# A change to a kernel

A Trainium2 kernel in raw Bass. Each change is traced through the code before it is run; then its result is given, and at the end why.

## The inputs

From the reference program:

~~~python
kernel_name = 'mk_early_fusion_embed_d1_tok_img1024_r4_1e73f5'
~~~

The reference program's inputs, by name, type and shape:

~~~text
x: float32 [8, 64, 256, 4]
x_txt: int32 [8, 128]
L0_tok_Wq_w: float32 [64, 64]
L0_tok_Wq_b: float32 [64]
L0_tok_Wk_w: float32 [64, 64]
L0_tok_Wk_b: float32 [64]
L0_tok_Wv_w: float32 [64, 64]
L0_tok_Wv_b: float32 [64]
L0_tok_w_bias: float32 [256, 256]
L0_tok_out_w: float32 [256, 256]
L0_tok_out_b: float32 [256]
L0_tok_ln_g: float32 [256]
L0_tok_ln_b: float32 [256]
L0_tok_local_mask: bool [256, 256]
L0_txt_emb: float32 [8000, 256]
L0_txt_Wq: float32 [4, 256, 256]
L0_txt_Wk: float32 [4, 256, 256]
L0_txt_Wv: float32 [4, 256, 256]
L0_txt_Wc: float32 [4, 256, 256]
L0_txt_W1: float32 [4, 256, 1024]
L0_txt_b1: float32 [4, 1024]
L0_txt_W2: float32 [4, 1024, 256]
L0_txt_b2: float32 [4, 256]
L0_txt_g1: float32 [4, 256]
L0_txt_be1: float32 [4, 256]
L0_txt_g2: float32 [4, 256]
L0_txt_be2: float32 [4, 256]
L0_attn_attention_mask: int32 [4, 1024]
L0_attn_Wq: float32 [256, 256]
L0_attn_bq: float32 [256]
L0_attn_Wqa: float32 [256, 256]
L0_attn_bqa: float32 [256]
L0_attn_Wk: float32 [256, 256]
L0_attn_bk: float32 [256]
L0_attn_Wka: float32 [256, 256]
L0_attn_bka: float32 [256]
L0_attn_Wv: float32 [256, 256]
L0_attn_bv: float32 [256]
L0_attn_gamma: float32 [256]
L0_attn_beta: float32 [256]
L0_ffn_w_g: float32 [256, 8]
L0_ffn_c_fc: float32 [8, 256, 1024]
L0_ffn_c_proj: float32 [8, 1024, 256]
~~~

## The kernel

This version passes the check below. Parts that the changes do not touch are left out, as marked.

~~~python
import concourse.bass as bass
from concourse import mybir
from contextlib import ExitStack
F32 = mybir.dt.float32
I32 = mybir.dt.int32
U32 = mybir.dt.uint32
U8 = mybir.dt.uint8
BF16 = mybir.dt.bfloat16
F32R = mybir.dt.float32r
ACT = mybir.ActivationFunctionType
ALU = mybir.AluOpType
AX = mybir.AxisListType
P = 128
B, F, L_TOK, HT = 8, 64, 256, 4
D = 256
DC = D // P
L_TXT = 128
VOCAB, H, KD, M, LAYERS = 8000, 16, 16, 1024, 4
MC = M // P
TPB = (L_TOK + L_TXT) // P
NT = B * TPB
E, TOPK = 8, 2
# ... lines 23 to 30 left out
START = 64
C_ID, C_TRI, C_STRI, C_ONE = 0, 128, 256, 384
C_EO, C_INV, C_IOTA, C_E960, C_NHALF = 512, 514, 517, 525, 533
C_TRASH = 534
C_PE = C_TRASH + TOPK * NT
C_ME, C_SC, C_EOQ = C_PE + D, C_PE + D + 2, C_PE + D + 4
C_BASE, C_SPARE, C_ROWID = C_EOQ + 2, C_EOQ + 2 + TOPK * E, C_EOQ + 2 + TOPK * E + 15
C_ALL = C_ROWID + NT
# ... lines 39 to 43 left out
    def link(self, ins):
        self.n += 1
        ins.then_inc(self.sem, 1)
        self.eng.wait_ge(self.sem, self.base + self.n)
    def end(self, per):
        assert self.n == per, self.n
def program(nc, a, out):
    with ExitStack() as ctx:
        def sb(name, shape, dt=F32):
            return ctx.enter_context(nc.sbuf_tensor(name, shape, dt))
# ... lines 54 to 59 left out
        K = sb("consts", [P, C_ALL])
        ident = K[:, C_ID:C_ID + P]
        tri = K[:, C_TRI:C_TRI + P]
        stri = K[:, C_STRI:C_STRI + P]
        ones = K[:, C_ONE:C_ONE + P]
        Hs = sb("hidden", [P, NT, D])
        ps = ctx.enter_context(nc.psum_tensor("banks", [P, 8, 512], F32))
        s = dict(nc=nc, a=a, out=out, sem=sem, K=K, ident=ident, tri=tri, stri=stri, ones=ones, Hs=Hs, ps=ps)
# ... lines 68 to 81 left out
        with blk:
            @blk.sync
            def _(sp):
                sp.dma_start(K[:], a["const"]).then_inc(k_ld, 16)
# ... lines 86 to 104 left out
        cut, at = {}, 0
# ... lines 106 to 117 left out
        s["txt_w"] = [dict(qkv=shared(txt_mem, f"w_qkv{p}", [P, DC, 3, D], F32), wc=shared(txt_mem, f"w_c{p}", [P, DC, D], F32), w1=shared(txt_mem, f"w_1{p}", [P, DC, M], F32),
                           w2=shared(txt_mem, f"w_2{p}", [P, MC, D], F32), vec=shared(txt_mem, f"w_vec{p}", [P, 5, D], F32), b1=shared(txt_mem, f"w_b1{p}", [P, MC], F32)) for p in range(2)]
        for f, made in built:
            if f is mid_phase:
                txt_mem.close()
                s["expert_w"] = dict(WS=shared(expert_mem, "w_raw", [P, 2, DC * M], F32),
                                     FC=[shared(expert_mem, f"w_fc_{x}0", [P, DC, M], F32R) for x in ("hi", "lo")],
                                     PJ=[shared(expert_mem, f"w_proj_{x}0", [P, MC, D], F32R) for x in ("hi", "lo")])
# ... lines 126 to 131 left out
def Hst(Hs, tile, c=None):
    x = Hs[:, bass.ds(tile, 1), :].rearrange("p o d -> p (o d)")
    return x if c is None else x[:, c * P:(c + 1) * P]
def load_text_layer(sp, s, lay, p):
# ... lines 136 to 138 left out
    for i, n in enumerate(("Wq", "Wk", "Wv")):
        sp.dma_start(w["qkv"][:, :, i, :], at(n)[bass.ds(lay, 1)].rearrange("o (c p) n -> p (o c) n", p=P)).then_inc(done, 16)
# ... lines 141 to 161 left out
def tok_phase(s, made):
# ... lines 163 to 169 left out
    nc, a, K, ident, Hs, ps, sb = s["nc"], s["a"], s["K"], s["ident"], s["Hs"], s["ps"], s["sb"]
# ... lines 171 to 193 left out
    with blk:
# ... lines 195 to 215 left out
        def _(pool):
# ... lines 217 to 219 left out
            for b in range(B):
                pool.indirect_dma_start(out=Hs[:, b * TPB + 2, :], out_offset=None, in_=a["L0_txt_emb"],
                                        in_offset=bass.IndirectOffsetOnAxis(ap=ids[:, b:b + 1], axis=0)).then_inc(txt["sw_emb"], 16)
            for t in range(B):
                pool.wait_ge(g["tvar_done"], START + t + 1)
                nc.gpsimd.tensor_tensor(out=RS[:, t % 2, :], in0=VE[:, t % 2, :], in1=K[:, C_NHALF:C_NHALF + 1].to_broadcast([P, 2]), op=ALU.pow).then_inc(g["trstd_done"], 1)
        @blk.tensor
        def _(pe):
# ... lines 228 to 242 left out
            def y_columns(t, tt):
                pe.wait_ge(g["y_done"], START + 2 * t + tt + 1)
                pe.wait_ge(g["yt_done"], START + 2 * t + tt)
                for c in range(DC):
                    last = nc.tensor.transpose(ps[:, 6, c * P:(c + 1) * P], Y[:, tt, c * P:(c + 1) * P], ident)
                last.then_inc(g["yt_tr"], 1)
            def out_project(t, tt):
                pe.wait_ge(g["yt_done"], START + 2 * t + tt + 1)
                pe.wait_ge(g["tz_scaled"], START + 2 * t + tt)
                for c in range(DC):
                    last = nc.tensor.matmul(ps[:, 7, 0:D], YT[:, tt, c, :], ow[:, c, :], start=(c == 0), stop=(c == DC - 1))
                last.then_inc(g["o_done"], 1)
            pe.wait_ge(s["consts_loaded"], 16)
            pe.wait_ge(g["tw_load"], START + 16 * 3)
            for i in range(3):
                last = nc.tensor.transpose(ps[0:F, 0, i * F:(i + 1) * F], wraw[:, i, :], ident[0:F, 0:F])
            last.then_inc(g["tw_tr"], 1)
            pe.wait_ge(g["tw_exp"], START + 1)
            for sc in range(2):
                for tc in range(2):
                    last = nc.tensor.transpose(ps[:, 4, sc * 256 + tc * P:sc * 256 + (tc + 1) * P], wb[:, tc, sc * P:(sc + 1) * P], ident)
# ... lines 264 to 270 left out
            for t in range(B):
# ... lines 272 to 276 left out
                out_project(t, 0)
                if t + 1 < B:
                    mix(t + 1, 0)
                out_project(t, 1)
# ... lines 281 to 283 left out
        def _(act):
            def exps(t, lt):
                u = t % 2
                if lt == 0:
                    act.wait_ge(g["mix_done"], START + 2 * t - 2)
                    act.wait_ge(g["tz_scaled"], START + 2 * t - 2)
                act.wait_ge(g["proj_done"], START + 2 * t + lt + 1)
                v = ps[:, 2 * lt:2 * lt + 2, :].rearrange("p b (h f) -> p (b h) f", f=256)
                nc.scalar.activation(EK[:, u, lt, D:2 * D].rearrange("p (h f) -> p h f", f=F), v[:, :, F:2 * F], ACT.Exp)
                nc.scalar.activation(EQ[:, u, lt, :].rearrange("p (h f) -> p h f", f=F), v[:, :, 0:F], ACT.Exp, scale=-1.0)
                nc.scalar.activation(XR[:, u, lt, :].rearrange("p (h f) -> p h f", f=F), v[:, :, 3 * F:4 * F], ACT.Copy).then_inc(g["tokact_done"], 1)
            def columns_out(t, tt):
                act.wait_ge(g["yt_tr"], START + 2 * t + tt + 1)
                act.wait_ge(g["o_done"], START + 2 * t + tt - 1)
                nc.scalar.activation(YT[:, tt, :, :].rearrange("p c n -> p (c n)"), ps[:, 6, 0:D], ACT.Copy).then_inc(g["yt_done"], 1)
# ... lines 299 to 302 left out
            for lt in range(2):
                exps(0, lt)
            for t in range(B):
                if t + 1 < B:
                    exps(t + 1, 0)
                    exps(t + 1, 1)
# ... lines 309 to 311 left out
        def _(dve):
# ... lines 313 to 336 left out
            def norm(t, tt):
# ... lines 338 to 342 left out
                ch.link(nc.vector.tensor_scalar(out=z, in0=z, scalar1=MV[:, u, tt, 0:1], scalar2=RS[:, u, tt:tt + 1], op0=ALU.subtract, op1=ALU.mult))
                ch.link(nc.vector.tensor_tensor(out=z, in0=z, in1=gb[:, 0, :], op=ALU.mult))
                nc.vector.tensor_tensor(out=Hst(Hs, t * TPB + tt), in0=z, in1=gb[:, 1, :], op=ALU.add).then_inc(g["tok_out"], 1)
# ... lines 346 to 351 left out
            nc.vector.tensor_copy(WT[0:F, :, 3 * F:], ident[0:F, None, 0:F].to_broadcast([F, HT, F])).then_inc(g["tw_ready"], 1)
# ... lines 353 to 359 left out
            ic.link(nc.vector.tensor_scalar(out=idn[:], in0=idf[:], scalar1=0.0, scalar2=float(VOCAB), op0=ALU.is_lt, op1=ALU.mult))
            ic.link(nc.vector.tensor_tensor(out=idf[:], in0=idf[:], in1=idn[:], op=ALU.add))
            ic.link(nc.vector.tensor_scalar(out=idf[:], in0=idf[:], scalar1=0.0, scalar2=float(VOCAB - 1), op0=ALU.max, op1=ALU.min))
# ... lines 363 to 373 left out
                norm(t - 1, 1)
                residual(t, 1)
            norm(B - 1, 0)
            norm(B - 1, 1)
def txt_phase(s, made):
# ... lines 379 to 385 stand in the diff
        return {n: sem(n) for n in names}
    g = made
    nc, a, K, ident, Hs, ps, sb = s["nc"], s["a"], s["K"], s["ident"], s["Hs"], s["ps"], s["sb"]
    G = 4
    NS = 8
    STEPS = 2 * LAYERS
    W = s["txt_w"]
    identB = sb("ident_bf", [P, P], BF16)
    SEL = sb("shift_rows", [P, DC, P], BF16)
    hT = sb("hT", [P, DC, G * P])
    QT = sb("qT", [P, DC, G * P])
    Q2 = sb("qT_masked", [P, DC, G, 2, P])
    KT = sb("kT", [P, DC, G * P])
    K2 = sb("kT_masked", [P, DC, G, 2, P])
# ... lines 400 to 406 stand in the diff
    T2 = sb("heads_norm", [P, 16, KD])
    OT = sb("heads_outT", [P, DC, P])
    Z = sb("z1", [P, G, D])
    H1B = sb("h1_b2", [P, 2, G, D])
    h1T = sb("h1T", [P, DC, G * P])
    F1T = sb("ff1T", [P, MC, G * P])
    ST = sb("txt_st", [P, 2, G, 6])
    MV = sb("txt_mv", [P, 2, G, 2])
# ... lines 415 to 421 stand in the diff
        return W[(t // 2) % 2]
    def weights_in(eng, t):
        if t % 2 == 0:
            lay = t // 2
            eng.wait_ge(g[f"w_loaded{lay % 2}"], START + 192 * (lay // 2) + 192)
    blk = nc.Block()
    with blk:
# ... lines 429 to 435 left out
        def _(pool):
            pool.memset(NMP[:], 0.0).then_inc(g["ones_set"], 1)
            pool.memset(VA[:, :, :, :, KD:], 1.0).then_inc(g["ones_set"], 1)
            def rstd1(t, j):
                pool.wait_ge(g["var1_done"], START + G * t + j + 1)
                nc.gpsimd.tensor_tensor(out=RS[:, 0, j:j + 1], in0=VE[:, 0, j:j + 1], in1=K[:, C_NHALF:C_NHALF + 1], op=ALU.pow).then_inc(g["rstd1_done"], 1)
            def add_b2(t, j):
# ... lines 443 to 445 left out
                nc.gpsimd.tensor_tensor(out=H1B[:, t % 2, j, :], in0=Z[:, j, :], in1=w_of(t)["vec"][:, 0, :], op=ALU.add).then_inc(g["h1b_done"], 1)
            def rstd2(t, j):
# ... lines 448 to 450 left out
                nc.gpsimd.tensor_tensor(out=RS[:, 1, j:j + 1], in0=VE[:, 1, j:j + 1], in1=K[:, C_NHALF:C_NHALF + 1], op=ALU.pow).then_inc(g["rstd2_done"], 1)
            for t in range(STEPS):
# ... lines 453 to 464 left out
                add_b2(t, 3)
            for j in range(G):
                rstd2(STEPS - 1, j)
        @blk.tensor
        def _(pe):
# ... lines 470 to 480 stand in the diff
                    weights_in(pe, t)
                pe.wait_ge(g["ht_done"], START + G * t + j + 1)
                pe.wait_ge(g["v_done"], START + G * t + j - 1)
# ... lines 484 to 535 stand in the diff
                pe.wait_ge(g["heads_done"], START + G * t + j + 1)
                pe.wait_ge(g["h1t_done"], START + G * t + j)
                for c in range(DC):
                    last = nc.tensor.matmul(ps[:, BE, 0:D], OT[:, c, :], w_of(t)["wc"][:, c, :], start=(c == 0), stop=(c == DC - 1))
                last.then_inc(g["wc_mm"], 1)
            def h1_columns(t, j):
                pe.wait_ge(g["h1_done"], START + G * t + j + 1)
                for c in range(DC):
                    last = nc.tensor.transpose(ps[:, BE, D + c * P:D + (c + 1) * P], Z[:, j, c * P:(c + 1) * P], ident)
                last.then_inc(g["h1_tr"], 1)
# ... lines 546 to 551 stand in the diff
                    pe.wait_ge(g["ff1_done"], START + MC * t + m - 1)
                for c in range(DC):
                    last = nc.tensor.matmul(ps[:, BD[m % 2], :], w_of(t)["w1"][:, c, m * P:(m + 1) * P], h1T[:, c, :], start=(c == 0), stop=(c == DC - 1))
                last.then_inc(g["ff1_mm"], 1)
            def down(t, j, part):
                if t < 0:
                    return
                if part == 0:
                    pe.wait_ge(g["ff1_done"], START + MC * t + MC)
                    if j >= 2:
                        pe.wait_ge(g["z2_done"], START + G * t + j - 1)
                for m in range(4 * part, 4 * part + 4):
                    last = nc.tensor.matmul(ps[:, BD[j % 2], 0:D], F1T[:, m, j * P:(j + 1) * P], w_of(t)["w2"][:, m, :], start=(m == 0), stop=(m == MC - 1))
                if part == 1:
                    last.then_inc(g["ff2_mm"], 1)
            pe.wait_ge(g["emb_ready"], START + 1)
            pe.wait_ge(g["aids_ready"], START + 1 + DC)
            pe.wait_ge(g["ones_set"], START + 2)
            for j in range(G):
# ... lines 571 to 653 stand in the diff
                down(STEPS - 1, j, 0)
                down(STEPS - 1, j, 1)
        @blk.scalar
# ... lines 657 to 678 stand in the diff
                for x in range(2):
                    act.wait_ge(g["st_mm"], START + 2 * n + x + 1)
                    nc.scalar.activation(PR[:, n % 2, x, :], ps[:, BB + x, :], ACT.Exp).then_inc(g["exp_done"], 1)
            def h1_out(t, j):
                act.wait_ge(g["h1_tr"], START + G * t + j + 1)
                nc.scalar.activation(h1T[:, :, j * P:(j + 1) * P], ps[:, BE, D:2 * D].rearrange("p (c l) -> p c l", c=DC), ACT.Copy).then_inc(g["h1t_done"], 1)
            def relu(t, m):
                if t < 0:
                    return
                act.wait_ge(g["ff1_mm"], START + MC * t + m + 1)
                nc.scalar.activation(F1T[:, m, :], ps[:, BD[m % 2], :], ACT.Relu, bias=w_of(t)["b1"][:, m:m + 1]).then_inc(g["ff1_done"], 1)
            for j in range(G):
                h_out(0, j)
            for j in range(G):
# ... lines 693 to 698 stand in the diff
                    weights_in(act, u)
                relu(u, 0)
                shift_out(t, 0)
                relu(u, 1)
                exps(t, 0)
# ... lines 704 to 706 left out
                exps(t, 1)
                relu(u, 4)
                shift_out(t, 2)
                relu(u, 5)
                exps(t, 2)
                relu(u, 6)
# ... lines 713 to 744 stand in the diff
        def _(dve):
            nc.vector.tensor_copy(identB[:], ident).then_inc(g["aids_ready"], 1)
            for c in range(DC):
                nc.vector.tensor_copy(SEL[:, c, :], K[:, C_SC + c:C_SC + c + 1].to_broadcast([P, P])).then_inc(g["aids_ready"], 1)
            dve.wait_ge(g["ones_set"], START + 2)
            dve.wait_ge(g["sw_emb"], 16 * B)
            hv = Hs[:].rearrange("p (b t) d -> p b t d", t=TPB)[:, :, TPB - 1, :]
            nc.vector.tensor_tensor(out=hv, in0=hv, in1=K[:, None, C_PE:C_PE + D].to_broadcast([P, B, D]), op=ALU.add).then_inc(g["emb_ready"], 1)
            ch = Chain(dve, g["txt_chain"])
# ... lines 754 to 772 stand in the diff
                dve.wait_ge(g["heads_read"], START + G * t + j + 1)
                ch.link(nc.vector.reciprocal(RC[:], T1[:, :, KD]))
                ch.link(nc.vector.tensor_tensor(out=T2[:], in0=T1[:, :, 0:KD], in1=RC[:, :, None].to_broadcast([P, 16, KD]), op=ALU.mult))
                dve.wait_ge(g["wc_mm"], START + G * t + j)
                nc.vector.transpose(OT[:].rearrange("p c l -> p (c l)"), T2[:].rearrange("p a k -> p (a k)")).then_inc(g["heads_done"], 1)
# ... lines 778 to 782 left out
            def norm(z, i, j, ga, be, to, count):
                ch.link(nc.vector.tensor_scalar(out=z, in0=z, scalar1=MV[:, i, j, 0:1], scalar2=RS[:, i, j:j + 1], op0=ALU.subtract, op1=ALU.mult))
                ch.link(nc.vector.tensor_tensor(out=z, in0=z, in1=ga, op=ALU.mult))
                nc.vector.tensor_tensor(out=to, in0=z, in1=be, op=ALU.add).then_inc(g[count], 1)
            def residual1(t, j):
# ... lines 788 to 790 left out
                nc.vector.tensor_tensor(out=Z[:, j, :], in0=ps[:, BE, 0:D], in1=Hst(Hs, tile_of(t, j)), op=ALU.add).then_inc(g["z1_done"], 1)
                dve.wait_ge(g["z1_done"], START + G * t + j + 1)
                stats(Z[:, j, :], 0, j, t, "var1_done")
            def norm1(t, j):
                dve.wait_ge(g["rstd1_done"], START + G * t + j + 1)
                norm(Z[:, j, :], 0, j, w_of(t)["vec"][:, 1, :], w_of(t)["vec"][:, 2, :], Z[:, j, :], "h1_done")
            def residual2(t, j):
                if t < 0:
                    return
                dve.wait_ge(g["ff2_mm"], START + G * t + j + 1)
                dve.wait_ge(g["h1b_done"], START + G * t + j + 1)
                z = H1B[:, t % 2, j, :]
                nc.vector.tensor_tensor(out=z, in0=ps[:, BD[j % 2], 0:D], in1=z, op=ALU.add).then_inc(g["z2_done"], 1)
                dve.wait_ge(g["z2_done"], START + G * t + j + 1)
                stats(z, 1, j, t, "var2_done")
            def norm2(t, j):
                if t < 0:
# ... lines 808 to 853 stand in the diff
                    norm2(STEPS - 1, j - 1)
            norm2(STEPS - 1, G - 1)
GROUPS = ((0, 1), (2, 3), (4, 5), (6,), (7,))
ROW = D + 4
C_TOK, C_IDX, C_W0, C_W1 = D, D + 1, D + 2, D + 3
def mid_phase(s, made):
# ... lines 860 to 869 left out
    nc, a, K, ident, Hs, ps, sb = s["nc"], s["a"], s["K"], s["ident"], s["Hs"], s["ps"], s["sb"]
# ... lines 871 to 875 left out
    SCALE = float(D) ** -0.5
# ... lines 877 to 906 left out
    NM = sb("a_negmax", [P, 2, TPB])
# ... lines 908 to 927 left out
    KEPT = sb("kept", [P, NG, TOPK])
    SL = sb("slots", [P, NG, TOPK])
# ... lines 930 to 948 left out
    with blk:
        @blk.sync
        def _(sp):
# ... lines 952 to 957 left out
            for n in range(NT):
                sp.wait_ge(g["attn_out"], START + n + 1)
                sp.dma_start(s["acc"][n * P:(n + 1) * P, :], Hs[:, n, :]).then_inc(g["acc_filled"], 16)
            sp.wait_ge(g["acc_filled"], START + 16 * (NT + 1))
        @blk.gpsimd
        def _(pool):
            def rstd1(b):
                pool.wait_ge(g["avar_done"], START + b + 1)
                nc.gpsimd.tensor_tensor(out=RS[:, b % 2, :], in0=VE[:, b % 2, :], in1=K[:, C_NHALF:C_NHALF + 1].to_broadcast([P, TPB]), op=ALU.pow).then_inc(g["arstd_done"], 1)
            def rstd3(b):
                pool.wait_ge(g["var3_done"], START + b + 1)
                nc.gpsimd.tensor_tensor(out=RS3[:], in0=VE3[:], in1=K[:, C_NHALF:C_NHALF + 1].to_broadcast([P, TPB]), op=ALU.pow).then_inc(g["rstd3_done"], 1)
# ... lines 970 to 998 left out
        def _(pe):
            pe.wait_ge(g["aw_load"], START + 16 * 13)
            for mc in range(DC):
                for c in range(DC):
                    last = nc.tensor.transpose(ps[:, 0, mc * D + c * P:mc * D + (c + 1) * P], W[:, c, 0, mc * P:(mc + 1) * P], ident)
# ... lines 1004 to 1016 left out
            def u_columns(n):
# ... lines 1018 to 1025 left out
                for c in range(DC):
                    last = nc.tensor.transpose(ps[:, u_bank(n), c * P:(c + 1) * P], U[:, (n // TPB) % 2, n % TPB, c * P:(c + 1) * P], ident)
                last.then_inc(g["u_tr"], 1)
            def project(n):
# ... lines 1030 to 1032 left out
                for i, bank, count in ((0, B_QA[n % 2], "qa_mm"), (1, B_KV, "kv_mm")):
                    if i == 1:
                        pe.wait_ge(g["keys_done"], START + n)
                    nc.tensor.matmul(ps[:, bank, :], onesB[0:3, :], ROWS[:, i * 2 * D:(i + 1) * 2 * D], start=True, stop=False)
                    for c in range(DC):
                        last = nc.tensor.matmul(ps[:, bank, :], GT[:, j, c, :], W[:, c, 2 * i:2 * i + 2, :].rearrange("p i n -> p (i n)"), start=False, stop=(c == DC - 1))
                    last.then_inc(g[count], 1)
            def running_sum(n, use, src):
                b, j = n // TPB, n % TPB
                bank = sum_bank(n, use)
                for i in range(j):
                    nc.tensor.matmul(ps[:, bank, 0:D], ones, src[:, i, :], start=(i == 0), stop=False)
                return nc.tensor.matmul(ps[:, bank, 0:D], tri, src[:, j, :], start=(j == 0), stop=True)
# ... lines 1046 to 1060 left out
            def mixed_columns(n):
# ... lines 1062 to 1069 left out
                for c in range(DC):
                    last = nc.tensor.transpose(ps[:, m_bank(n), c * P:(c + 1) * P], Mx[:, n % TPB, c * P:(c + 1) * P], ident)
                last.then_inc(g["m_tr"], 1)
            def key_logits(n):
                j, bank = n % TPB, sum_bank(n, 1)
# ... lines 1075 to 1079 left out
                nc.tensor.matmul(ps[:, bank, 0:D], onesB[0:3, :], ROWS[:, 4 * D:5 * D], start=True, stop=False)
                for c in range(DC):
                    last = nc.tensor.matmul(ps[:, bank, 0:D], MT[:, j, c, :], WKA[:, c, :], start=False, stop=(c == DC - 1))
                last.then_inc(g["klog_mm"], 1)
            def x_columns(n):
# ... lines 1085 to 1092 left out
                for c in range(DC):
                    last = nc.tensor.transpose(ps[:, x_bank(n), c * P:(c + 1) * P], X3[:, n, c * P:(c + 1) * P], ident)
# ... lines 1095 to 1148 left out
        def _(act):
            act.wait_ge(g["wqT_tr"], START + 1)
            nc.scalar.activation(WQT[:].rearrange("p c n -> p (c n)"), ps[:, 0, :], ACT.Copy).then_inc(g["wqT_done"], 1)
            def normed(b):
                u = b % 2
                act.wait_ge(g["shift1_done"], START + b + 1)
                for j in range(TPB):
                    if b >= 2:
                        act.wait_ge(g["u_tr"], START + TPB * (b - 2) + j + 1)
                    nc.scalar.activation(U[:, u, j, :], Hst(Hs, TPB * b + j), ACT.Identity, scale=RS[:, u, j:j + 1], bias=SH[:, u, j:j + 1]).then_inc(g["u_done"], 1)
            def columns_out(n):
                act.wait_ge(g["u_tr"], START + n + 1)
                act.wait_ge(g["kv_mm"], START + n - 2)
                for c in range(DC):
                    last = nc.scalar.activation(GT[:, n % TPB, c, :], ps[:, u_bank(n), c * P:(c + 1) * P], ACT.Identity, scale=COL[:, 0, c:c + 1], bias=COL[:, 1, c:c + 1])
                last.then_inc(g["gt_done"], 1)
            def exp1(n):
# ... lines 1166 to 1168 left out
                nc.scalar.activation(E1[:, j, :], ps[:, B_QA[n % 2], D:2 * D], ACT.Exp, bias=NM[:, 0, j:j + 1], accum_out=SM[:, 0, j:j + 1]).then_inc(g["exp1_done"], 1)
            def kv_out(n):
# ... lines 1171 to 1174 left out
                nc.scalar.activation(KV[:, b % 2, j, :], ps[:, B_KV, :], ACT.Copy, scale=K[:, C_INV + j:C_INV + j + 1]).then_inc(g["keys_done"], 1)
            def mixed_out(n):
                act.wait_ge(g["m_tr"], START + n + 1)
                act.wait_ge(g["klog_mm"], START + n - 2)
                nc.scalar.activation(MT[:, n % TPB, :, :].rearrange("p c n -> p (c n)"), ps[:, m_bank(n), 0:D], ACT.Copy).then_inc(g["mt_done"], 1)
            def exp2(n):
# ... lines 1181 to 1183 left out
                nc.scalar.activation(E2[:, j, :], ps[:, sum_bank(n, 1), 0:D], ACT.Exp, bias=NM[:, 1, j:j + 1], accum_out=SM[:, 1, j:j + 1]).then_inc(g["exp2_done"], 1)
            def x_rows(b):
                act.wait_ge(g["shift3_done"], START + b + 1)
                for j in range(TPB):
                    n = TPB * b + j
                    nc.scalar.activation(X3[:, n, 0:D], Hst(Hs, n), ACT.Identity, scale=RS3[:, j:j + 1], bias=SH3[:, j:j + 1]).then_inc(g["x_done"], 1)
            def x_columns_out(n):
# ... lines 1191 to 1193 left out
                nc.scalar.activation(XT[:, n % TPB, :, :].rearrange("p c n -> p (c n)"), ps[:, x_bank(n), 0:D], ACT.Copy).then_inc(g["rt_done"], 1)
# ... lines 1195 to 1198 left out
            def weight_hi(i):
                x, cols = i // 4, slice((i % 4) * 512, (i % 4) * 512 + 512)
                act.wait_ge(xp[f"ew_loaded{x}"], START + 16)
                nc.scalar.activation(first_w[x][0][:, cols], WS[:, x, cols], ACT.Copy).then_inc(g[("fc0_hi", "pj0_hi")[x]], 1)
# ... lines 1203 to 1242 left out
        def _(dve):
# ... lines 1244 to 1247 left out
            def stats1(b):
# ... lines 1249 to 1251 left out
                for j in range(TPB):
                    last = nc.vector.bn_stats(ST[:, u, j, :], Hst(Hs, TPB * b + j))
# ... lines 1254 to 1263 left out
            def row_max1(n):
# ... lines 1265 to 1267 left out
                nc.vector.tensor_reduce(out=NM[:, 0, j:j + 1], in_=ps[:, B_QA[n % 2], D:2 * D], op=ALU.max, axis=AX.X, negate=True).then_inc(g["max1_done"], 1)
# ... lines 1269 to 1280 left out
            def row_max2(n):
                j = n % TPB
                dve.wait_ge(g["klog_mm"], START + n + 1)
                nc.vector.tensor_reduce(out=NM[:, 1, j:j + 1], in_=ps[:, sum_bank(n, 1), 0:D], op=ALU.max, axis=AX.X, negate=True).then_inc(g["max2_done"], 1)
# ... lines 1285 to 1293 left out
            def add_rows(n):
                dve.wait_ge(g["tm_done"], START + n + 1)
                nc.vector.tensor_tensor(out=Hst(Hs, n), in0=TM[:, n % TPB, :], in1=Hst(Hs, n), op=ALU.add).then_inc(g["attn_out"], 1)
            def stats3(b):
                for j in range(TPB):
                    dve.wait_ge(g["attn_out"], START + TPB * b + j + 1)
                    last = nc.vector.bn_stats(ST3[:, j, :], Hst(Hs, TPB * b + j))
# ... lines 1301 to 1311 left out
            def picks(i):
# ... lines 1313 to 1329 left out
                nc.vector.tensor_tensor(out=GAP[:, 0:nt], in0=TP[:, 1, 0:nt], in1=TP[:, 0, 0:nt], op=ALU.subtract).then_inc(g["gap_done"], 1)
# ... lines 1331 to 1344 left out
            def slots(i):
# ... lines 1346 to 1349 left out
                kept, sl = KEPT[:, 0:nt, :], SL[:, 0:nt, :]
# ... lines 1351 to 1365 left out
                nc.vector.tensor_tensor(out=SI[:, t0:t0 + nt, :], in0=sl, in1=kept, op=ALU.subtract).then_inc(g["slots_done"], 1)
# ... lines 1367 to 1394 left out
            nc.vector.scalar_tensor_tensor(out=ROWS[:], in0=BP[:, 2, :], scalar=ident[0:3, 2:3], in1=ROWS[:], op0=ALU.mult, op1=ALU.add).then_inc(g["bias_rows"], 1)
            shift1(1)
            dve.wait_ge(g["zeros_set"], START + 1)
            nc.vector.tensor_copy(Z0[:, :, C_TOK].bitcast(I32), K[:, C_SPARE:C_SPARE + 15]).then_inc(g["zeros_set"], 1)
# ... lines 1399 to 1443 left out
def expert_phase(s, made):
# ... lines 1445 to 1450 left out
    nc, a, K, ident, Hs, ps, sb = s["nc"], s["a"], s["K"], s["ident"], s["Hs"], s["ps"], s["sb"]
    TH = CTN // 2
    WS = s["expert_w"]["WS"]
    FC = [s["expert_w"]["FC"], [sb(f"w_fc_{x}1", [P, DC, M], F32R) for x in ("hi", "lo")]]
    PJ = [s["expert_w"]["PJ"], [sb(f"w_proj_{x}1", [P, MC, D], F32R) for x in ("hi", "lo")]]
# ... lines 1456 to 1465 left out
    STEPS = 2 * E
    PIECES = 4
    PW = DC * M // PIECES
    def piece(n, i):
        if n % 2 == 1 and (n + 1) // 2 < E:
            x, to, which = (n + 1) // 2, FC, 0
        elif n % 2 == 0 and n >= 2:
            x, to, which = n // 2, PJ, 1
# ... lines 1474 to 1479 left out
    with blk:
# ... lines 1481 to 1519 left out
        def _(pe):
# ... lines 1521 to 1542 left out
            def down(n):
                h, e = n % 2, n // 2
                if e == 0:
                    pe.wait_ge(g["w_split1"], START + 1)
                else:
                    pe.wait_ge(g["pj_lo"], START + PIECES * e)
                pe.wait_ge(g["g_split"], START + n * MC + MC)
                for t in range(TH):
                    pe.wait_ge(g["ye_done"], START + n * TH + (t - 1))
                    for m in range(MC):
                        for x, y in PAIRS:
                            last = nc.tensor.matmul(ps[0:CT, 5 + t % 2, 0:D], GH[x][:, h, m, t * CT:(t + 1) * CT], PJ[e % 2][y][:, m, :],
                                                    start=((m, x, y) == (0, 0, 0)), stop=((m, x) == (MC - 1, 1)))
                    last.then_inc(g["down_mm"], 1)
# ... lines 1557 to 1566 left out
        def _(act):
            def weight_hi(n, i):
# ... lines 1569 to 1578 left out
                nc.scalar.activation(hi, raw, ACT.Copy).then_inc(g[("fc_hi", "pj_hi")[which]], 1)
            for n in range(STEPS):
                h = n % 2
                act.wait_ge(g["down_mm"], START + n * TH - TH)
                for m in range(MC):
# ... lines 1584 to 1587 left out
                    nc.scalar.activation(GH[0][:, h, m, :], G4[:, m % 4, :], ACT.Copy).then_inc(g["g_hi"], 1)
# ... lines 1589 to 1596 left out
        def _(dve):
# ... lines 1598 to 1613 left out
            def columns_out(n):
# ... lines 1615 to 1619 left out
                for c in range(DC):
                    dve.wait_ge(g["xt_hi"], START + 2 * n + (c + 1))
                    nc.vector.tensor_tensor(out=XT[1][:, h, c, :], in0=ps[:, c, 0:HALF], in1=XT[0][:, h, c, :].bitcast(F32), op=ALU.subtract).then_inc(g["xt_done"], 1)
            def weight_lo(n, i):
# ... lines 1624 to 1628 left out
                nc.vector.tensor_tensor(out=lo, in0=raw, in1=hi.bitcast(F32), op=ALU.subtract).then_inc(g[("fc_lo", "pj_lo")[which]], 1)
            def split_gelu(n):
                dve.wait_ge(g["down_mm"], START + n * TH - TH)
                for m in range(MC):
                    dve.wait_ge(g["g_hi"], START + n * MC + m + 1)
                    nc.vector.tensor_tensor(out=GH[1][:, n % 2, m, :], in0=G4[:, m % 4, :], in1=GH[0][:, n % 2, m, :].bitcast(F32), op=ALU.subtract).then_inc(g["g_split"], 1)
# ... lines 1635 to 1698 left out
~~~

## The check

Each version is built for the chip and then run in the instruction-level simulator with its race detector on. The run must end, and the outputs must be finite and agree with the reference within bounds. A version can fail by a data race, a semaphore race, a deadlock, NaN or inf, wrong values, a read of memory that it has not written, or a refusal by the build. The simulator fills memory that was never written with NaN and refuses most reads of bytes that still belong to an earlier tile.

## Change 1, to the kernel above

~~~diff
--- before.py
+++ after.py
@@ -379,7 +379,7 @@
     sem = s["sem"]
     if made is None:
         names = ["ids_loaded", "ids_chain", "ids_ready", "sw_emb", "emb_ready", "w_loaded0", "w_loaded1", "aids_ready", "ones_set",
-                 "h_tr", "ht_done", "qk_mm", "q_done", "k_done", "v_mm", "v_done", "s_mm", "shift_done", "shift_tr", "shiftT_done",
+                 "h_tr", "ht_done", "qk_mm", "q_done", "q2_done", "k_done", "k2_done", "v_mm", "v_done", "s_mm", "shift_done", "shift_tr", "shiftT_done", "strips_mm",
                  "st_mm", "exp_done", "pv_mm", "heads_read", "heads_done", "wc_mm", "z1_done", "var1_done", "rstd1_done", "h1_done", "h1b_done",
                  "h1_tr", "h1t_done", "ff1_mm", "ff1_done", "ff2_mm", "z2_done", "var2_done", "rstd2_done", "txt_out",
                  "txt_chain", "txt_waited"]
@@ -400,7 +400,7 @@
     VA = sb("v_ones", [P, 2, G, H, 2 * KD])
     NM = sb("neg_max", [P, 8])
     NMP = sb("shift_parts", [P, G, 32], BF16)
-    NMT = sb("shiftT", [P, 2, P], BF16)
+    NMT = sb("shiftT", [P, 2, 2, P], BF16)
     PR = sb("probsT", [P, 2, 2, 512])
     T1 = sb("heads_raw", [P, 16, 32])
     RC = sb("recip", [P, 16])
@@ -415,7 +415,7 @@
     VE = sb("txt_ve", [P, 2, G])
     RS = sb("txt_rs", [P, 2, G])
     BA, BB, BC, BE, BD = 0, 2, 4, 5, (6, 7)
-    BV = (BD[0], BA + 1)
+    BV = (BA, BA + 1)
     def tile_of(t, j):
         return (t % 2) * (G * TPB) + j * TPB + 2
     def w_of(t):
@@ -470,11 +470,11 @@
             def h_columns(t, j):
                 if t >= 2:
                     pe.wait_ge(g["txt_out"], START + G * (t - 2) + j + 1)
-                    if j == 0:
-                        pe.wait_ge(g["z2_done"], START + G * (t - 2) + G)
-                pe.wait_ge(g["ht_done"], START + G * t + j)
+                    if j < 2:
+                        pe.wait_ge(g["z2_done"], START + G * (t - 2) + 3 + j)
+                pe.wait_ge(g["ht_done"], START + G * t + j - 1)
                 for c in range(DC):
-                    last = nc.tensor.transpose(ps[:, BD[1], c * P:(c + 1) * P], Hst(Hs, tile_of(t, j), c), ident)
+                    last = nc.tensor.transpose(ps[:, BD[j % 2], c * P:(c + 1) * P], Hst(Hs, tile_of(t, j), c), ident)
                 last.then_inc(g["h_tr"], 1)
             def v_rows(t, j):
                 if j == 0:
@@ -484,52 +484,84 @@
                 for c in range(DC):
                     last = nc.tensor.matmul(ps[:, BV[j % 2], 0:D], hT[:, c, j * P:(j + 1) * P], w_of(t)["qkv"][:, c, 2, :], start=(c == 0), stop=(c == DC - 1))
                 last.then_inc(g["v_mm"], 1)
-            def qk_columns(t, dc):
-                pe.wait_ge(g["v_done"], START + G * t + G)
-                pe.wait_ge(g["ht_done"], START + G * t + G)
-                for i, bank in ((1, BA + dc), (0, BD[dc])):
-                    for c in range(DC):
-                        last = nc.tensor.matmul(ps[:, bank, :], w_of(t)["qkv"][:, c, i, dc * P:(dc + 1) * P], hT[:, c, :], start=(c == 0), stop=(c == DC - 1))
-                    last.then_inc(g["qk_mm"], 1)
-            def scores(t, sl):
-                j, p = sl // 2, sl % 2
+            def k_columns(t, dc):
+                if dc == 0:
+                    pe.wait_ge(g["v_done"], START + G * t + G)
+                    pe.wait_ge(g["ht_done"], START + G * t + G)
+                    if t > 0:
+                        pe.wait_ge(g["exp_done"], START + 2 * NS * t)
+                for c in range(DC):
+                    last = nc.tensor.matmul(ps[:, BB + dc, :], w_of(t)["qkv"][:, c, 1, dc * P:(dc + 1) * P], hT[:, c, :], start=(c == 0), stop=(c == DC - 1))
+                last.then_inc(g["qk_mm"], 1)
+            def q_columns(t, dc):
+                for c in range(DC):
+                    last = nc.tensor.matmul(ps[:, BD[dc], :], w_of(t)["qkv"][:, c, 0, dc * P:(dc + 1) * P], hT[:, c, :], start=(c == 0), stop=(c == DC - 1))
+                last.then_inc(g["qk_mm"], 1)
+            def score(t, sl, i):
+                j, c, r = sl // 2, sl % 2, 32 * i
+                return nc.tensor.matmul(ps[:, BA + i % 2, (i // 2) * 256:(i // 2 + 1) * 256], QT[r:r + 32, c, j * P:(j + 1) * P],
+                                        K2[r:r + 32, c, j, :, :].rearrange("p e l -> p (e l)"), start=True, stop=True)
+            def scores_upper(t, sl):
+                if sl < 2:
+                    pe.wait_ge(g["q_done"], START + 2 * t + sl + 1)
+                    pe.wait_ge(g["k2_done"], START + 2 * t + sl + 1)
+                for i in (2, 3):
+                    last = score(t, sl, i)
                 if sl == 0:
-                    pe.wait_ge(g["q_done"], START + 2 * t + 2)
-                    pe.wait_ge(g["k_done"], START + 2 * t + 2)
-                for c in range(DC):
-                    for x in range(2):
-                        r = 32 * (2 * p + x)
-                        last = nc.tensor.matmul(ps[:, BA + x, c * 256:(c + 1) * 256], QT[r:r + 32, c, j * P:(j + 1) * P],
-                                                K2[r:r + 32, c, j, :, :].rearrange("p e l -> p (e l)"), start=True, stop=True)
+                    last.then_inc(g["strips_mm"], 1)
+            def scores_lower(t, sl):
+                if sl == 0:
+                    pe.wait_ge(g["strips_mm"], START + NS * t + t + 1)
+                for i in (0, 1):
+                    last = score(t, sl, i)
                 last.then_inc(g["s_mm"], 1)
+            def score_by_key(t, sl, i):
+                j, c, r = sl // 2, sl % 2, 32 * i
+                nc.tensor.matmul(ps[:, BB + i % 2, (i // 2) * 256:(i // 2 + 1) * 256], KT[r:r + 32, c, j * P:(j + 1) * P],
+                                 Q2[r:r + 32, c, j, :, :].rearrange("p e l -> p (e l)"), start=True, stop=False)
+            def shift(t, sl, i):
+                c, r = sl % 2, 32 * i
+                return nc.tensor.matmul(ps[:, BB + i % 2, (i // 2) * 256:(i // 2 + 1) * 256], SEL[r:r + 32, c, :],
+                                        NMT[r:r + 32, sl % 2, :, :].rearrange("p e l -> p (e l)"), start=False, stop=True)
             def shift_columns(t, sl):
                 pe.wait_ge(g["shift_done"], START + NS * t + sl + 1)
                 nc.tensor.transpose(ps[:, BA, 0:P // 2].bitcast(BF16), NMP[:].rearrange("p b r -> p (b r)"), identB[:]).then_inc(g["shift_tr"], 1)
-            def scores_by_key(t, sl):
-                j, p, n = sl // 2, sl % 2, NS * t + sl
+            def slot(t, sl):
+                n = NS * t + sl
                 pe.wait_ge(g["shiftT_done"], START + n + 1)
-                for c in range(DC):
-                    for x in range(2):
-                        r = 32 * (2 * p + x)
-                        nc.tensor.matmul(ps[:, BB + x, c * 256:(c + 1) * 256], KT[r:r + 32, c, j * P:(j + 1) * P],
-                                         Q2[r:r + 32, c, j, :, :].rearrange("p e l -> p (e l)"), start=True, stop=False)
-                    for x in range(2):
-                        r = 32 * (2 * p + x)
-                        last = nc.tensor.matmul(ps[:, BB + x, c * 256:(c + 1) * 256], SEL[r:r + 32, c, :],
-                                                NMT[r:r + 32, :, :].rearrange("p e l -> p (e l)"), start=False, stop=True)
-                        if c == DC - 1:
-                            last.then_inc(g["st_mm"], 1)
+                if sl < 2:
+                    pe.wait_ge(g["q2_done"], START + 2 * t + sl + 1)
+                if sl == 0:
+                    pe.wait_ge(g["k2_done"], START + 2 * t + 2)
+                    pe.wait_ge(g["k_done"], START + 2 * t + 2)
+                else:
+                    pe.wait_ge(g["exp_done"], START + 2 * n)
+                for i in (0, 1):
+                    score_by_key(t, sl, i)
+                if sl + 1 < NS:
+                    scores_upper(t, sl + 1)
+                for i in (0, 1):
+                    last = shift(t, sl, i)
+                last.then_inc(g["strips_mm"], 1)
+                if sl > 0:
+                    values(t, sl - 1)
+                pe.wait_ge(g["strips_mm"], START + n + t + 2)
+                if sl + 1 < NS:
+                    scores_lower(t, sl + 1)
+                for i in (2, 3):
+                    score_by_key(t, sl, i)
+                for i in (2, 3):
+                    shift(t, sl, i).then_inc(g["st_mm"], 1)
             def values(t, sl):
-                j, p, n = sl // 2, sl % 2, NS * t + sl
+                j, c, n = sl // 2, sl % 2, NS * t + sl
                 pe.wait_ge(g["heads_read"], START + G * t + j)
                 pe.wait_ge(g["v_done"], START + G * t + j + 1)
                 pe.wait_ge(g["exp_done"], START + 2 * n + 2)
-                for b in range(4):
-                    for x in range(2):
-                        i = 2 * p + x
-                        c, e = b // 2, b % 2
+                for e in range(2):
+                    for i in range(4):
+                        b = 2 * (i // 2) + e
                         to = ps[32 * i:32 * i + 32, BC, c * 256:(c + 1) * 256].rearrange("p (q e l) -> p q e l", e=2, l=32)[:, :, e, :]
-                        last = nc.tensor.matmul(to, VA[:, t % 2, j, c * 8 + 2 * i + e, :], PR[:, n % 2, x, b * P:(b + 1) * P].rearrange("p (q l) -> p q l", l=32),
+                        last = nc.tensor.matmul(to, VA[:, t % 2, j, c * 8 + 2 * i + e, :], PR[:, n % 2, i % 2, b * P:(b + 1) * P].rearrange("p (q l) -> p q l", l=32),
                                                 start=True, stop=True, tile_position=(0, 32 * i))
                 last.then_inc(g["pv_mm"], 1)
             def out_project(t, j):
@@ -546,6 +578,8 @@
             def up(t, m):
                 if t < 0:
                     return
+                if m < 2:
+                    pe.wait_ge(g["q2_done"], START + 2 * (t + 1) + m + 1 if t + 1 < STEPS else START + 2 * STEPS)
                 if m == 0:
                     pe.wait_ge(g["h1t_done"], START + G * t + G)
                 if m >= 2:
@@ -571,83 +605,75 @@
                 h_columns(0, j)
             for j in range(G):
                 v_rows(0, j)
-            for dc in range(DC):
-                qk_columns(0, dc)
-            scores(0, 0)
+            k_columns(0, 0)
+            q_columns(0, 0)
+            k_columns(0, 1)
+            scores_upper(0, 0)
+            q_columns(0, 1)
+            scores_lower(0, 0)
             for t in range(STEPS):
                 u = t - 1
                 up(u, 0)
                 shift_columns(t, 0)
                 up(u, 1)
-                scores_by_key(t, 0)
-                scores(t, 1)
+                slot(t, 0)
                 up(u, 2)
-                values(t, 0)
                 shift_columns(t, 1)
                 up(u, 3)
-                scores_by_key(t, 1)
-                scores(t, 2)
+                slot(t, 1)
                 up(u, 4)
-                values(t, 1)
                 shift_columns(t, 2)
                 up(u, 5)
-                scores_by_key(t, 2)
-                scores(t, 3)
-                out_project(t, 0)
+                slot(t, 2)
                 up(u, 6)
-                values(t, 2)
                 shift_columns(t, 3)
                 up(u, 7)
-                scores_by_key(t, 3)
-                scores(t, 4)
+                slot(t, 3)
+                out_project(t, 0)
                 down(u, 0, 0)
-                values(t, 3)
-                h1_columns(t, 0)
                 shift_columns(t, 4)
                 down(u, 0, 1)
-                scores_by_key(t, 4)
-                scores(t, 5)
+                slot(t, 4)
+                down(u, 1, 0)
+                shift_columns(t, 5)
+                h1_columns(t, 0)
+                down(u, 1, 1)
+                slot(t, 5)
                 out_project(t, 1)
-                down(u, 1, 0)
-                values(t, 4)
-                shift_columns(t, 5)
-                down(u, 1, 1)
-                scores_by_key(t, 5)
-                scores(t, 6)
                 down(u, 2, 0)
-                values(t, 5)
-                h1_columns(t, 1)
                 shift_columns(t, 6)
                 down(u, 2, 1)
-                scores_by_key(t, 6)
-                scores(t, 7)
-                out_project(t, 2)
+                slot(t, 6)
                 down(u, 3, 0)
                 down(u, 3, 1)
-                values(t, 6)
                 more = t + 1 < STEPS
                 shift_columns(t, 7)
+                h1_columns(t, 1)
+                slot(t, 7)
                 if more:
                     h_columns(t + 1, 0)
-                scores_by_key(t, 7)
-                if more:
                     h_columns(t + 1, 1)
                     v_rows(t + 1, 0)
+                out_project(t, 2)
+                if more:
                     h_columns(t + 1, 2)
                     v_rows(t + 1, 1)
                 values(t, 7)
-                h1_columns(t, 2)
                 if more:
                     h_columns(t + 1, 3)
                     v_rows(t + 1, 2)
                     v_rows(t + 1, 3)
+                h1_columns(t, 2)
+                if more:
+                    k_columns(t + 1, 0)
                 out_project(t, 3)
                 if more:
-                    qk_columns(t + 1, 0)
-                    qk_columns(t + 1, 1)
+                    q_columns(t + 1, 0)
+                    k_columns(t + 1, 1)
+                    scores_upper(t + 1, 0)
+                    q_columns(t + 1, 1)
+                    scores_lower(t + 1, 0)
                 h1_columns(t, 3)
-                if more:
-                    scores(t + 1, 0)
             for m in range(MC):
                 up(STEPS - 1, m)
             for j in range(G):
@@ -657,22 +683,21 @@
         def _(act):
             def h_out(t, j):
                 act.wait_ge(g["h_tr"], START + G * t + j + 1)
-                nc.scalar.activation(hT[:, :, j * P:(j + 1) * P], ps[:, BD[1], 0:D].rearrange("p (c l) -> p c l", c=DC), ACT.Copy).then_inc(g["ht_done"], 1)
+                nc.scalar.activation(hT[:, :, j * P:(j + 1) * P], ps[:, BD[j % 2], 0:D].rearrange("p (c l) -> p c l", c=DC), ACT.Copy).then_inc(g["ht_done"], 1)
             def v_out(t, j):
                 act.wait_ge(g["v_mm"], START + G * t + j + 1)
                 nc.scalar.activation(VA[:, t % 2, j, :, 0:KD], ps[:, BV[j % 2], 0:D].rearrange("p (h k) -> p h k", k=KD), ACT.Copy).then_inc(g["v_done"], 1)
             def q_out(t, dc):
                 act.wait_ge(g["qk_mm"], START + 4 * t + 2 * dc + 2)
-                nc.scalar.activation(QT[:, dc, :], ps[:, BD[dc], :], ACT.Copy, scale=float(KD) ** -0.5)
+                nc.scalar.activation(QT[:, dc, :], ps[:, BD[dc], :], ACT.Copy, scale=float(KD) ** -0.5).then_inc(g["q_done"], 1)
+            def q_masked(t, dc):
                 for e in range(2):
                     last = nc.scalar.activation(Q2[:, dc, :, e, :], ps[:, BD[dc], :].rearrange("p (g l) -> p g l", g=G), ACT.Copy, scale=K[:, C_EOQ + e:C_EOQ + e + 1])
-                last.then_inc(g["q_done"], 1)
+                last.then_inc(g["q2_done"], 1)
             def shift_out(t, sl):
-                p = sl % 2
                 act.wait_ge(g["shift_tr"], START + NS * t + sl + 1)
                 for e in range(2):
-                    last = nc.scalar.activation(NMT[64 * p:64 * p + 64, e, :], ps[64 * p:64 * p + 64, BA, 0:P // 2].bitcast(BF16), ACT.Copy,
-                                                scale=K[64 * p:64 * p + 64, C_ME + e:C_ME + e + 1])
+                    last = nc.scalar.activation(NMT[:, sl % 2, e, :], ps[:, BA, 0:P // 2].bitcast(BF16), ACT.Copy, scale=K[:, C_ME + e:C_ME + e + 1])
                 last.then_inc(g["shiftT_done"], 1)
             def exps(t, sl):
                 n = NS * t + sl
@@ -693,6 +718,8 @@
                 v_out(0, j)
             for dc in range(DC):
                 q_out(0, dc)
+            for dc in range(DC):
+                q_masked(0, dc)
             for t in range(STEPS):
                 u = t - 1
                 if u >= 0:
@@ -713,32 +740,34 @@
                 shift_out(t, 3)
                 relu(u, 7)
                 exps(t, 3)
-                h1_out(t, 0)
                 shift_out(t, 4)
                 exps(t, 4)
                 shift_out(t, 5)
+                h1_out(t, 0)
                 exps(t, 5)
-                h1_out(t, 1)
                 shift_out(t, 6)
                 exps(t, 6)
                 more = t + 1 < STEPS
                 shift_out(t, 7)
+                h1_out(t, 1)
+                exps(t, 7)
                 if more:
                     h_out(t + 1, 0)
-                exps(t, 7)
-                if more:
                     h_out(t + 1, 1)
                     v_out(t + 1, 0)
                     h_out(t + 1, 2)
                     v_out(t + 1, 1)
-                h1_out(t, 2)
-                if more:
                     h_out(t + 1, 3)
                     v_out(t + 1, 2)
                     v_out(t + 1, 3)
-                    for dc in range(DC):
-                        q_out(t + 1, dc)
+                h1_out(t, 2)
+                if more:
+                    q_out(t + 1, 0)
+                    q_masked(t + 1, 0)
+                    q_out(t + 1, 1)
                 h1_out(t, 3)
+                if more:
+                    q_masked(t + 1, 1)
             for m in range(MC):
                 relu(STEPS - 1, m)
         @blk.vector
@@ -754,19 +783,20 @@
             ch.begin(0)
             def k_out(t, dc):
                 dve.wait_ge(g["qk_mm"], START + 4 * t + 2 * dc + 1)
-                kt = ps[:, BA + dc, :].rearrange("p (g l) -> p g l", g=G)
-                nc.vector.tensor_copy(KT[:, dc, :], ps[:, BA + dc, :])
+                kt = ps[:, BB + dc, :].rearrange("p (g l) -> p g l", g=G)
                 for e in range(2):
                     last = nc.vector.tensor_scalar(out=K2[:, dc, :, e, :], in0=kt, scalar1=K[:, C_EO + e:C_EO + e + 1], scalar2=None, op0=ALU.mult)
-                last.then_inc(g["k_done"], 1)
+                last.then_inc(g["k2_done"], 1)
+            def k_plain(t, dc):
+                nc.vector.tensor_copy(KT[:, dc, :], ps[:, BB + dc, :]).then_inc(g["k_done"], 1)
             def row_max(t, sl):
-                p = sl % 2
+                c = sl % 2
                 dve.wait_ge(g["s_mm"], START + NS * t + sl + 1)
                 ch.link(nc.vector.tensor_reduce(out=NM[:], in_=ps[:, BA:BA + 2, :].rearrange("p b (i l) -> p (b i) l", i=4), op=ALU.max, axis=AX.X, negate=True))
-                parts = NMP[:, 2 * p:2 * p + 2, 0:8].rearrange("p b (i x) -> p b i x", x=2)
-                nm = NM[:].rearrange("p (b i) -> p b i", b=2)
-                ch.link(nc.vector.tensor_copy(parts[:, :, :, 0], nm))
-                nc.vector.tensor_tensor(out=parts[:, :, :, 1], in0=nm, in1=parts[:, :, :, 0], op=ALU.subtract).then_inc(g["shift_done"], 1)
+                parts = NMP[:, :, 4 * c:4 * c + 4].rearrange("p (h b) (e x) -> p b h e x", b=2, x=2)
+                nm = NM[:].rearrange("p (b h e) -> p b h e", b=2, h=2)
+                ch.link(nc.vector.tensor_copy(parts[:, :, :, :, 0], nm))
+                nc.vector.tensor_tensor(out=parts[:, :, :, :, 1], in0=nm, in1=parts[:, :, :, :, 0], op=ALU.subtract).then_inc(g["shift_done"], 1)
             def heads_out(t, j):
                 dve.wait_ge(g["pv_mm"], START + NS * t + 2 * j + 2)
                 nc.vector.transpose(T1[:].rearrange("p a l -> p (a l)"), ps[:, BC, :]).then_inc(g["heads_read"], 1)
@@ -808,46 +838,50 @@
                     return
                 dve.wait_ge(g["rstd2_done"], START + G * t + j + 1)
                 norm(H1B[:, t % 2, j, :], 1, j, w_of(t)["vec"][:, 3, :], w_of(t)["vec"][:, 4, :], Hst(Hs, tile_of(t, j)), "txt_out")
-            for dc in range(DC):
-                k_out(0, dc)
+            k_out(0, 0)
+            k_plain(0, 0)
             row_max(0, 0)
+            k_out(0, 1)
+            k_plain(0, 1)
             for t in range(STEPS):
                 u = t - 1
                 weights_in(dve, t)
                 row_max(t, 1)
                 row_max(t, 2)
+                row_max(t, 3)
                 heads_out(t, 0)
-                row_max(t, 3)
+                row_max(t, 4)
                 residual1(t, 0)
                 norm1(t, 0)
-                row_max(t, 4)
+                row_max(t, 5)
                 heads_out(t, 1)
                 residual2(u, 0)
-                row_max(t, 5)
+                row_max(t, 6)
                 residual1(t, 1)
+                residual2(u, 1)
                 norm1(t, 1)
                 norm2(u, 0)
-                residual2(u, 1)
-                row_max(t, 6)
+                row_max(t, 7)
+                residual2(u, 2)
+                residual2(u, 3)
                 heads_out(t, 2)
-                residual2(u, 2)
                 norm2(u, 1)
-                row_max(t, 7)
                 residual1(t, 2)
-                residual2(u, 3)
+                norm2(u, 2)
                 norm1(t, 2)
-                norm2(u, 2)
                 norm2(u, 3)
                 heads_out(t, 3)
                 more = t + 1 < STEPS
+                if more:
+                    k_out(t + 1, 0)
                 residual1(t, 3)
                 if more:
-                    k_out(t + 1, 0)
+                    k_plain(t + 1, 0)
                 norm1(t, 3)
                 if more:
+                    row_max(t + 1, 0)
                     k_out(t + 1, 1)
-                if more:
-                    row_max(t + 1, 0)
+                    k_plain(t + 1, 1)
             for j in range(G):
                 residual2(STEPS - 1, j)
                 if j:
~~~

### Trace

1. Hunks in order.
 - Names: adds q2_done, k2_done, strips_mm.
 - NMT goes from [P,2,P] to [P,2,2,P] in BF16, +512 bytes per partition.
 - BV goes from banks (6,1) to (0,1).
 - h_columns alternates banks 6/7, with new z2_done and ht_done waits.
 - K columns move to banks 2/3. Scores are split into upper and lower row strips. `slot` replaces scores_by_key, and values covers one c with four strips.
 - up gains a q2_done wait. The PE order is rewritten.
 - ACT: q_out and q_masked are split, shift_out covers all partitions, and the order changes.
 - - DVE: k_out and k_plain are split, the NMP view changes, and residuals and norms are reordered.

2. strips_mm counts. Per t there is one increment in `scores_upper(t, 0)` and one in each of 8 slots, so 9. After scores_upper(t,0) the count is 9t+1, and the wait is `START + NS * t + t + 1`, equal. After slot sl it is 9t+sl+2, and the wait `START + n + t + 2` matches. At t=0, sl=0 that is 2; at t=7, sl=7 it is 72. Counts close.

3. Do different row tiles meet in one bank? Strip i uses rows 32i and bank base+i%2, so strips 0 and 2 share a bank in different row tiles. The Trainium skill's PSUM page makes software order such writes. In slot: score_by_key 0,1 to banks 2,3; scores_upper 2,3 to banks 0,1; shift 0,1 to banks 2,3, then the increment. The wait precedes scores_lower 0,1 (banks 0,1) and score_by_key 2,3 (banks 2,3). The increment sits on shift(…,1), not on scores_upper, but the TensorE page states that matmuls complete in program order, so it covers scores_upper too. For sl=0 it sits on scores_upper itself. Next slot: banks 2,3 wait `exp_done 2n`; banks 0,1 wait shiftT_done. Ordered.

4. Do start flags destroy a partial sum? Bank 2: key score i=0 start, shift i=0 adds, then i=2 start clears the bits only, after group i=0 is complete. Shift i=2 then adds in columns 256:512. Bank 3 likewise. The data of columns 0:256 stays. st_mm comes once per bank: i=2 frees bank 2, i=3 frees bank 3, as exps waits 2n+x+1.

5. Index agreement. Score column is (i//2)*256+e*128 in bank i%2. NM is ordered (b,h,e) with b=i%2, h=i//2. NMP view `(h b)` gives G index 2h+b=i, and column 4c+2e+x. The old column was (2c+e)*2+x, the same, so SEL and C_ME still select the right rows. The other c's columns hold memset zeros or the previous slot's finite values, and SEL excludes them as it did the other c before. values: b=2*(i//2)+e, offset b*128, head c*8+2i+e; output strip 32i, column half c. Correct. The parts operand has partition plus three free dims, within the DVE's 3-D patterns.

6. NMT, NMP and PR reuse. shift_out(sl) writes NMT[sl%2], last read by shift(sl-2), which precedes shift_tr(sl) on PE. row_max(sl+1) writes NMP only after s_mm(sl+1), issued after shift_columns(sl). exps(n) writes PR[n%2]; its reader values(n-2) sits in slot n-1 (or before the next t), before st_mm(n). Closed.

7. Banks 0/1 for V. Before v_rows(t+1,0), bank 0 was read by row_max(t,7) (shift_done waited in shift_columns) and by shift_out(t,7) (shiftT_done in slot 7). v_rows(…,2) waits v_done 4t'+1. Scores follow k_columns' wait `v_done G*t+G`. Closed.

8. Banks 2/3 for K. k_columns(t',0) waits exp_done 16t', which is all of the previous step's exps. slot(t',0) waits k2_done and k_done 2t'+2 before overwriting. qk_mm order is k0,q0,k1,q1: values 1,2,3,4; k_out waits 1 and 3, q_out 2 and 4.

9. Banks 6/7. h_columns(t+1,0) waits z2_done 4(t-1)+3, which is residual2(u,2) on bank 6; j=1 waits +4, bank 7. For t'=1 there is no such wait, but slot(0,0) and slot(0,1) waited q2_done 1 and 2, the last readers. j=2 waits ht_done 4t'+1, so h_out 0 is done. q_columns follow ht_done G*t'+G. up(t'-1,0) waits q2_done 2t'+1, up(…,1) 2t'+2. q_out on the same bank is earlier on the FIFO ACT queue. Tail: up(7,0) waits h1t_done 32, which needs norm1(7,3), after residual2(6,3) on DVE. Closed.

10. Does QT, Q2, KT or K2 get overwritten early? Each write waits qk_mm of the new step, later on PE than score readers of the old step. scores_upper(t,1) waits q_done and k2_done 2t+2; slot 0 and 1 wait q2_done per c. Closed.

11. Deadlock, middle step t=3, u=2. Slot 3's values(3,2) waits heads_read 13; heads_out(3,0) follows row_max 3 and needs values 1 from slot 2. row_max 4 needs slot 3, then residual1(0) needs out_project(0), right after slot 3. h1_columns(0) needs norm1(0), ahead of row_max 5 on DVE. Slot 5's values 4 needs heads_out(1), after row_max 5, with values 3 in slot 4. residual2(2,0) needs down(2,0,1), before slot 4. row_max 6 needs slot 5; residual1(1) needs out_project(1), after it. down(2,3,0) needs residual2(2,1), which is behind that residual1. h1_columns(1) needs norm1(1), before row_max 7. Slot 7's values 6 needs heads_out(2), behind residual2(2,3), whose down precedes shift_columns 7.

12. Step turn. h_columns(4,1) needs norm2(2,1), after heads_out(3,2). out_project(3,2) precedes h_columns(4,2), which needs norm2(2,2), behind residual1(3,2). heads_out(3,3) needs values 7, issued before h_columns(4,3). k_out(4,0) needs k_columns(4,0), before out_project(3,3). scores_upper(4,0) needs k2_done 9 and q_done 9, both before waits on later PE work. ACT runs h1_out(3,2) first, fed by h1_columns(3,2), already issued. row_max(4,0) runs before k_out(4,1), needing only c=0. h1_out(3,3) before q_masked(4,1) is fed before up(3,1). No cycle among printed lines.

13. Could GPSIMD's order cycle with the new DVE order? Lines 453 to 464 are left out. All residuals but res1(t,2) against res2(u,3) keep relative order. `norm2(u, 2)` now precedes `norm1(t, 2)`, which would hang if add_b2(t,2) stood before rstd2(u,2) on the pool queue. The printed lines do not decide this. add_b2(t,3) is last in the loop, which is consistent with either order.

14. Bank 5: out_project(t,j) waits h1t_done 4t+j, and each h1_columns follows h1_done for that j. j=1, 2 and 3 keep alternation. OT waits wc_mm. Bank 4 is guarded by heads_read. Space growth is 512 bytes and three semaphores; the totals cannot be formed.

15. Weighing: the riskiest new access is the lower/upper strip pair in one bank, closed by `pe.wait_ge(g["strips_mm"], START + n + t + 2)`. Buffers, counts and layouts agree. What remains is the unseen pool order, a possible hang but not shown. The forecast is a pass.

Verdict before the run: it passes the check (chance of passing: 82 in 100).

### Result

The version passed the check. It also gave the right result on a Trainium2 chip.

## Why change 1 passed

A near version failed with a data race:

~~~text
PsumBankConflict: PSUM bank conflict (core 0): PE WRITE(banks) and the earlier PE WRITE(banks) both use PSUM bank 0, partitions 0-31, and nothing orders them: the earlier instruction is PE instruction #190 and engine PE is only synchronized with PE instructions through #187. PSUM collision: two Tensor Engine matmuls from different row tiles (stationary operands at SBUF partitions 64 and 0, tiling mode 32x128) write the same PSUM bank quadrant (partitions 0-127 and 0-127) without ordering. The PE array runs different row tiles of one tiling mode concurrently; on trn2 this is NRT error 1004 (PSUM_COLLISION) at 4 or more fp32 columns per matmul and silently wrong sums at 1-2 columns.
[cut]
~~~

From that version to this one:

~~~diff
--- before.py
+++ after.py
@@ -380,5 +380,5 @@
     if made is None:
         names = ["ids_loaded", "ids_chain", "ids_ready", "sw_emb", "emb_ready", "w_loaded0", "w_loaded1", "aids_ready", "ones_set",
-                 "h_tr", "ht_done", "qk_mm", "q_done", "q2_done", "k_done", "k2_done", "v_mm", "v_done", "s_mm", "shift_done", "shift_tr", "shiftT_done",
+                 "h_tr", "ht_done", "qk_mm", "q_done", "q2_done", "k_done", "k2_done", "v_mm", "v_done", "s_mm", "shift_done", "shift_tr", "shiftT_done", "strips_mm",
                  "st_mm", "exp_done", "pv_mm", "heads_read", "heads_done", "wc_mm", "z1_done", "var1_done", "rstd1_done", "h1_done", "h1b_done",
                  "h1_tr", "h1t_done", "ff1_mm", "ff1_done", "ff2_mm", "z2_done", "var2_done", "rstd2_done", "txt_out",
@@ -507,6 +507,10 @@
                     pe.wait_ge(g["k2_done"], START + 2 * t + sl + 1)
                 for i in (2, 3):
-                    score(t, sl, i)
+                    last = score(t, sl, i)
+                if sl == 0:
+                    last.then_inc(g["strips_mm"], 1)
             def scores_lower(t, sl):
+                if sl == 0:
+                    pe.wait_ge(g["strips_mm"], START + NS * t + t + 1)
                 for i in (0, 1):
                     last = score(t, sl, i)
@@ -538,7 +542,9 @@
                     scores_upper(t, sl + 1)
                 for i in (0, 1):
-                    shift(t, sl, i)
+                    last = shift(t, sl, i)
+                last.then_inc(g["strips_mm"], 1)
                 if sl > 0:
                     values(t, sl - 1)
+                pe.wait_ge(g["strips_mm"], START + n + t + 2)
                 if sl + 1 < NS:
                     scores_lower(t, sl + 1)
~~~

The riskiest point is two row strips that share one bank. `score` writes `ps[:, BA + i % 2, ...]` from rows `32 * i`, so strips 0 and 2 (partitions 0 and 64) both write bank 0, and strips 1 and 3 write bank 1. The by-key scores and shifts do the same in banks 2 and 3. The PSUM page of the Trainium skill and the message give the rule: different row tiles run concurrently, and software must order their writes to one bank.

The near version had no `strips_mm`. Its message names bank 0 and stationary operands at partitions 64 and 0, which is `score` with i=2 and then i=0. The pair is likely the first one, `scores_upper(0, 0)` against `scores_lower(0, 0)`. PE was synchronized only through #187, and the earlier write was #190.

For sl=0 the passing version increments on strip 3 of `scores_upper` and waits for 9t+1 in `scores_lower`. In each slot, `last.then_inc(g["strips_mm"], 1)` sits on `shift(t, sl, 1)`. The wait `START + n + t + 2` then stands before `scores_lower(t, sl + 1)` and before strips 2 and 3 by key. Matmuls complete in program order, so that one increment also covers the earlier `scores_upper(t, sl + 1)`.

The trace in hindsight. The forecast was right. Step 3 decided it: it names the shared banks, the different row tiles, and the increment on `shift` that also covers `scores_upper`. Step 2's counts recompute: nine increments per t, 9t+1 at the first wait, 9t+sl+2 in a slot, 72 at the end. The values in steps 8, 9, 11 and 12 (16t', 4(t-1)+3, 13, 9) also agree with the code.



Step 13 rested on the left-out Pool lines. The pass settles that doubt, since that order did not hang, and the unformed space total of step 14, since the version built and ran.

To carry over. When matmuls are split over row strips that share a PSUM bank, check that between two different strips of one bank PE has a wait that shows the earlier strip's matmul complete (on an increment attached to that matmul or to a later PE matmul, or on another engine's increment made after such a wait, as with `exp_done` here) or an explicit drain. Recount that semaphore over the first, middle and last trips.
